# A change to a kernel

A Trainium2 kernel in raw Bass. Each change is traced through the code before it is run; then its result is given, and at the end why.

## The inputs

From the reference program:

~~~python
kernel_name = 'mk_decoder_postln_d1_seqx_r8_4365b9'
~~~

The reference program's inputs, by name, type and shape:

~~~text
x: float32 [8, 128, 128]
ctx_1024: float32 [8, 77, 128]
L0_attn_w_qkv: float32 [128, 3072]
L0_attn_w_conv: float32 [16, 1, 13, 1]
L0_attn_w_fc: float32 [1024, 128]
L0_attn_b_fc: float32 [128]
L0_ffn_gate_w: float32 [128, 8]
L0_ffn_w1: float32 [8, 128, 512]
L0_ffn_b1: float32 [8, 512]
L0_ffn_w2: float32 [8, 512, 128]
L0_ffn_b2: float32 [8, 128]
~~~

## The kernel

This version passes the check below. Parts that the changes do not touch are left out, as marked.

~~~python
from contextlib import ExitStack
import concourse.bass as bass
from concourse import mybir
F32 = mybir.dt.float32
U32 = mybir.dt.uint32
ALU = mybir.AluOpType
ACT = mybir.ActivationFunctionType
AX_X = mybir.AxisListType.X
P = 128
B, N, D = 8, 128, 128
H, DH = 16, 64
M = 32
L = N // M
ITERS = 6
K = 13
S = 77
E, F = 8, 512
FK = F // P
PAIRS = H // 2
HG = H // 4
GROUPS = B * HG
CH = 4
GC = GROUPS // CH
RING = 3
PV_BANKS = (1, 2, 5)
QM_BANKS = (6, 7, 0)
CT_BANKS = (7, 0, 3, 4)
NB = B * N // P + E - 1
EPS = 1e-5
BANK = 512
QKL_BANKS = (6, 7, 0, 1, 4, 5, 6, 7)
WT_BANKS = (4, 5, 0, 1, 6, 7)
GG_VECTOR = (5, 7, 9, 11, 13, 15)
U_VECTOR = (0, 2)
U_SCALAR = (1, 3, 4, 5, 6, 7)
GG_SCALAR = tuple(h for h in range(H) if h not in GG_VECTOR)
ROW = D + 2
NS = 4
LOADS = ((NS, 6), (6, NB))
NO_ROW = 2048.0
W1_SLOTS, B2_SLOTS = 4, 8
HB = B // 2
DE = D + E + 1
ROUND = 1.5 * 2.0 ** 30
EARLY = 4
T_BANKS = (6, 7, 4, 5)
XA_BANK = (6, 4)
def cubic_factors():
    r = 4.0
    for _ in range(60):
        r -= (((r - 7) * r + 15) * r - 13) / ((3 * r - 14) * r + 15)
    return r, r - 7, 13 / r
ROOT, QB, QA = cubic_factors()
def program(nc, x, ctx_in, w_qkv, w_conv, w_fc, b_fc, gate_w, w1, b1, w2, b2, out):
    ctx = ExitStack()
    with ctx:
        def sb(name, shape, dtype=F32):
            return ctx.enter_context(nc.sbuf_tensor(name, shape, dtype))
        def sem(name):
            return ctx.enter_context(nc.semaphore(name))
        banks = ctx.enter_context(nc.psum_tensor("banks", [P, 8, BANK], F32))
        bank = [banks[:, i, :] for i in range(8)]
        ident = sb("ident", [P, P])
        eye_a = sb("eye_a", [P, M])
# ... lines 65 to 68 left out
        WT = sb("WT", [P, 3, PAIRS, D])
        wfc = sb("wfc", [P, PAIRS, D])
        NV = sb("NV", [P, H, D])
        qkl = sb("qkl", [P, PAIRS, 2, B * M])
        GG = sb("GG", [P, B, 2, H, M])
# ... lines 74 to 76 left out
        YT = sb("YT", [P, 2, BANK])
        A2 = sb("A2", [P, GROUPS, M])
        A2T = sb("A2T", [P, GROUPS, M])
        V = sb("V", [P, GROUPS, 2, M])
        MM = sb("MM", [P, GROUPS, 2, M])
        GB = sb("GB", [P, GROUPS, M])
# ... lines 83 to 93 left out
        before = sb("before", [P, P])
# ... lines 95 to 106 left out
        U = gg_flat[:, 4096:8192].rearrange("p (b g d) -> p b g d", b=B, g=HG)
        CT = A1[:].rearrange("p b h m -> p (b h m)").rearrange("p (b g n) -> p b g n", b=B, g=HG)
        W = A2T
        xTr = GB[:].rearrange("p g m -> p (g m)").rearrange("p (b n) -> p b n", b=B)
        R = E3
# ... lines 112 to 133 left out
        Q = WT[:].rearrange("p w a d -> p (w a d)")[:, 0:GROUPS * M].rearrange("p (g m) -> p g m", g=GROUPS)
# ... lines 135 to 137 left out
        zero_done, ident_ready, const_ready = sem("zero_done"), sem("ident_ready"), sem("const_ready")
        taps_zero, taps_rev, taps_ready, xb_ready = (sem("taps_zero"), sem("taps_rev"), sem("taps_ready"),
                                                     sem("xb_ready"))
        ve, ac = sem("vector_step"), sem("scalar_step")
# ... lines 142 to 148 left out
        peak_ready, peak_mm, cinv_ready, c_mm, c_ready = (sem("peak_ready"), sem("peak_mm"), sem("cinv_ready"),
                                                          sem("c_mm"), sem("c_ready"))
        P0_mm, W0_ready = sem("P0_mm"), sem("W0_ready")
        ctxT_mm, ctxT_ready, b1T_ready = sem("ctxT_mm"), sem("ctxT_ready"), sem("b1T_ready")
        NV_mm, NV_ready = sem("NV_mm"), sem("NV_ready")
        sim1_mm, sim1_shift, exp1_done, rsum1, A1_ready = (sem("sim1_mm"), sem("sim1_shift"), sem("exp1_done"),
                                                           sem("rsum1"), sem("A1_ready"))
        sim3_mm, max3_ready, exp3_done, rsum3, attn3_ready = (sem("sim3_mm"), sem("max3_ready"), sem("exp3_done"),
                                                              sem("rsum3"), sem("attn3_ready"))
        E3T_mm, E3T_ready, YT_mm, YT_ready = sem("E3T_mm"), sem("E3T_ready"), sem("YT_mm"), sem("YT_ready")
        R_mm, R_ready = sem("R_mm"), sem("R_ready")
        CT_mm, CT_ready = sem("CT_mm"), sem("CT_ready")
        PV_mm, MM_ready, Q_ready, QM_mm, V_ready = (sem("PV_mm"), sem("MM_ready"), sem("Q_ready"), sem("QM_mm"),
                                                    sem("V_ready"))
        U_mm, U_vector, U_scalar = sem("U_mm"), sem("U_vector"), sem("U_scalar")
        attn_mm, var_ready, std_ready, x1_ready = sem("attn_mm"), sem("var_ready"), sem("std_ready"), sem("x1_ready")
        x1T_mm, x1T_ready, cs_mm, gx_ready, xa_mm = (sem("x1T_mm"), sem("x1T_ready"), sem("cs_mm"), sem("gx_ready"),
                                                     sem("xa_mm"))
        x2_ready, res_ready, gsum_ready, gwc_ready = sem("x2_ready"), sem("res_ready"), sem("gsum_ready"), sem("gwc_ready")
        ctxg_mm, ctxe_ready, nmr_ready = sem("ctxg_mm"), sem("ctxe_ready"), sem("nmr_ready")
        gate_scaled, gate_exp, weight_ready = sem("gate_scaled"), sem("gate_exp"), sem("weight_ready")
        counting_ready, slot_no_ready, chosen_ready, sorted_mm = (sem("counting_ready"), sem("slot_no_ready"),
# ... lines 171 to 182 left out
        w1_in = [sem(f"w1_in{n}") for n in range(W1_SLOTS)]
        b2_in = [sem(f"b2_in{n}") for n in range(B2_SLOTS)]
        rows_stored = [sem("rows_stored0"), sem("rows_stored1")]
        padded = nc.dram_tensor("padded_taps", (H, 2 * P - 1), F32)
        xs_dram = nc.dram_tensor("sorted_tokens", (NB * P, ROW), F32)
        toeplitz = bass.AP(padded, 0, [[1, P], [2 * P - 1, H], [1, N]])
        cols = {}
        at = 0
        for name, n in (("mx2", GROUPS), ("rs2", GROUPS), ("cs", GROUPS), ("rows", GROUPS), ("peak", 2), ("pk", 2),
                        ("prod", 1), ("cinv", 1), ("c", 1), ("mx1", B * H), ("rs1", B * H), ("nm3", B * HG),
                        ("s3", B * HG), ("r3", B * HG), ("bn", 6 * NB), ("mv", 2 * NB), ("sd", NB), ("rstd", NB),
                        ("mhalf", 1), ("pos", 1),
                        ("gmx", B), ("nm", HB), ("grs", B), ("gp", B * E), ("gs", B * E), ("nmr", B), ("gsm", B),
                        ("gm0", (1 + 2 * HB) * E), ("gm1", (1 + 2 * HB) * E), ("tri", E * E),
                        ("nb0", E), ("nb", E), ("start", E), ("base", E), ("cum", 2 * E), ("room", E), ("move", E),
                        ("carry", (1 + HB) * E), ("over", HB * E),
                        ("slots", HB * E), ("slot", B), ("bexp", NB)):
            cols[name] = (at, n)
            at += n
        assert at <= 1440
        def stat(name, lo=0, n=None):
            a, k = cols[name]
            return st[:, a + lo:a + lo + (k if n is None else n)]
        steps = ITERS * CH
        def ring(k):
            return slice(GC * (k % RING), GC * (k % RING) + GC)
        def expert_numbers(engine, lo, hi):
            _, values = nc.values_load_multi_w_load_instructions(expert_u[0:1, lo:hi], engines=[engine], min_val=0,
                                                                 max_val=E - 1)
            return list(values)
        def xa(n):
            return banks[:, XA_BANK[n]:XA_BANK[n] + 2, 0:2 * DE].rearrange("p k (b c) -> p k b c", b=2)
        def xa_of(b):
            return xa(b // HB)[:, b % HB // 2, b % 2, :]
        def slot_rows(t):
            return t.ap().rearrange("(j p) c -> p j c", p=P)
        def GG_stored(h):
            if h in GG_VECTOR:
                return GG_vector, GG_VECTOR.index(h) + 1
            return GG_scalar, GG_SCALAR.index(h) + 1
        def quad(q):
            return slice(M * q, M * (q + 1))
        block = ctx.enter_context(nc.Block())
        @block.sync
        def _(sp):
# ... lines 228 to 233 left out
            sp.dma_start(ctxn[:], ctx_in.rearrange("b s d -> s b d")).then_inc(in_ctx, 16)
            sp.dma_start(bfc, b_fc.rearrange("(a d) -> a d", a=1).broadcast_to([P, D])).then_inc(in_bfc, 16)
            sp.dma_start(b1n, b1.rearrange("e (k p) -> (e k) p", k=FK)).then_inc(in_b1, 16)
            sp.wait_ge(taps_ready, 1)
# ... lines 238 to 245 left out
            def first_weights(j):
                if j >= W1_SLOTS:
                    sp.wait_ge(up_mm, j - W1_SLOTS + 1)
                sp.dma_start(w1b[:, j % W1_SLOTS, :], w1[experts[j], :, :]).then_inc(w1_in[j % W1_SLOTS], 16)
            def second_bias(j):
                if j >= B2_SLOTS:
                    sp.wait_ge(down_read, j - B2_SLOTS + 1)
                sp.dma_start(b2b[:, j % B2_SLOTS, :], b2.rearrange("(a e) d -> a e d", a=1).broadcast_to([P, E, D])[:, experts[j], :]
                             ).then_inc(b2_in[j % B2_SLOTS], 16)
# ... lines 255 to 276 left out
        def _(pool):
# ... lines 278 to 282 left out
            nc.gpsimd.memset(ident[:], 0.0).then_inc(zero_done, 1)
            pool.wait_ge(zero_done, 1)
            nc.gpsimd.affine_select(out=ident[:], in_=ident[:], compare_op=ALU.not_equal, fill=1.0, base=0,
                                    pattern=[[-1, P]], channel_multiplier=1).then_inc(ident_ready, 1)
            nc.gpsimd.memset(tapr[:], 0.0).then_inc(taps_zero, 1)
            nc.gpsimd.memset(ones[:], 1.0).then_inc(const_ready, 1)
            for e in range(E):
                nc.gpsimd.memset(prio[:, e:e + 1], float(E - e)).then_inc(const_ready, 1)
            nc.gpsimd.memset(before[:], 1.0).then_inc(route_const, 1)
            nc.gpsimd.memset(ones_pp[:], 1.0).then_inc(route_const, 1)
            nc.gpsimd.memset(below[:], 0.0).then_inc(route_const, 1)
            for j in range(NB):
                nc.gpsimd.memset(block_no[:, j:j + 1], float(P * j)).then_inc(route_const, 1)
            pool.wait_ge(route_const, 3 + NB)
            nc.gpsimd.affine_select(out=before[:], in_=before[:], compare_op=ALU.is_gt, fill=0.0, base=0,
                                    pattern=[[1, P]], channel_multiplier=-1).then_inc(route_const, 1)
            for e in range(1, E):
                nc.gpsimd.memset(below[:, e, 0:e], 1.0).then_inc(route_const, 1)
            pool.wait_ge(taps_zero, 1)
            pool.wait_ge(in_taps, 16)
            first = P - 1 - K // 2
            nc.gpsimd.tensor_copy(tapr[:, first:first + K], taps[:, ::-1]).then_inc(taps_rev, 1)
            pool.wait_ge(taps_rev, 1)
            nc.gpsimd.tensor_scalar(tapr[:, P - 1:P], tapr[:, P - 1:P], 1.0, None, ALU.add).then_inc(taps_ready, 1)
            pool.wait_ge(ident_ready, 1)
            for q in range(4):
                eye = ident[quad(q), quad(q)]
                nc.gpsimd.tensor_scalar(eye_a[quad(q), :], eye, QA, None, ALU.mult).then_inc(const_ready, 1)
            pool.wait_ge(const_ready, 1 + E + 4)
            nc.gpsimd.tensor_copy(res[:, 0:D], ident[:]).then_inc(res_ready, 1)
            nc.gpsimd.memset(res[:, DE:2 * DE], 0.0).then_inc(res_ready, 1)
            nc.gpsimd.memset(res[:, DE - 1:DE], 1.0 / D).then_inc(res_ready, 1)
            pool.wait_ge(xT_ready, 2)
            nc.gpsimd.tensor_copy(xTr, xT[:].rearrange("p (b n) -> p b n", b=B)[:, :, ::-1]).then_inc(xTr_ready, 1)
            pool.wait_ge(in_bfc, 16)
            nc.gpsimd.tensor_tensor(xb[:], x_sb[:], bfc.unsqueeze(1).broadcast_to([P, B, D]), ALU.add
                                    ).then_inc(xb_ready, 1)
            pool.wait_ge(c_ready, 1)
            for n in range(2):
                nc.gpsimd.tensor_scalar(V[:, 16 * n:16 * n + 16, 1, :], A2[:, 16 * n:16 * n + 16], stat("c"), None,
                                        ALU.mult).then_inc(W0_ready, 1)
            for b in range(B):
                pool.wait_ge(rsum3, b + 1)
                nc.gpsimd.tensor_tensor(E3[:, b], E3[:, b], stat("r3", HG * b, HG).unsqueeze(2)
                                        .broadcast_to([P, HG, N]), ALU.mult).then_inc(attn3_ready, 1)
                pool.wait_ge(rsum1, b + 1)
                nc.gpsimd.tensor_tensor(A1[:, b], A1[:, b], stat("rs1", H * b, H).unsqueeze(2)
                                        .broadcast_to([P, H, M]), ALU.mult).then_inc(A1_ready, 1)
            pool.wait_ge(QM_mm, steps)
            nc.gpsimd.memset(xs, 0.0).then_inc(xs_zero, 1)
            pool.wait_ge(counting_ready, 1)
            for n in range(NS):
                nc.gpsimd.tensor_scalar(slot_no[:, P * n:P * n + P], counting[:], float(P * n), None, ALU.add
                                        ).then_inc(slot_no_ready, 1)
            pool.wait_ge(pos_ready, 1)
            for b in range(B):
                nc.gpsimd.tensor_scalar(x2e[:, b, D + 1:ROW], stat("pos"), float(N * b) - NO_ROW, None, ALU.add
                                        ).then_inc(number_ready, 1)
            pool.wait_ge(minus_half, 1)
            def deviation(n):
                lo = HB * (n % 2)
                pool.wait_ge(var_ready, n + 1)
                nc.gpsimd.tensor_tensor(stat("rstd", lo, HB), stat("sd", lo, HB), stat("mhalf").broadcast_to([P, HB]),
                                        ALU.pow).then_inc(std_ready, 1)
            def sort_rows(n, lo, hi):
                pool.wait_ge(x2_ready, hi)
                pool.wait_ge(weight_ready, n + 1)
                pool.wait_ge(slot_ready, n + 1)
                for b in range(lo, hi):
                    nc.gpsimd.indirect_dma_start(out=xs_dram.ap(),
                                                 out_offset=bass.IndirectOffsetOnAxis(slot_u[:, b:b + 1], 0),
                                                 in_=x2e[:, b, :], in_offset=None).then_inc(xs_sent, 16)
            for n in range(3):
                deviation(n)
            pool.wait_ge(xs_cleared, 16)
            pool.wait_ge(number_ready, B)
            sort_rows(0, 0, 1)
            deviation(3)
            sort_rows(0, 1, HB)
            sort_rows(1, HB, B)
            def slot_deviation(j):
                pool.wait_ge(slot_var, j + 1)
                nc.gpsimd.tensor_tensor(stat("rstd", j, 1), stat("sd", j, 1), stat("mhalf"), ALU.pow
                                        ).then_inc(slot_rstd, 1)
            slot_deviation(0)
            for j in range(NB):
                if j + 1 < NB:
                    slot_deviation(j + 1)
                pool.wait_ge(number_ready, B + 1 + sum(j >= lo for lo, _ in LOADS))
                pool.wait_ge(ys_ready, j + 1)
                nc.gpsimd.indirect_dma_start(out=out.rearrange("b n d -> (b n) d"),
                                             out_offset=bass.IndirectOffsetOnAxis(number_u[:, j:j + 1], 0),
# ... lines 375 to 377 left out
        def _(pe):
# ... lines 379 to 385 left out
            def weights_transposed(pairs):
                for m in pairs:
                    n = m // 4
                    i = tr(bank[WT_BANKS[n]][:, P * (m % 4):P * (m % 4) + P], wqkv[:, P * m:P * m + P], ident[:])
                if m % 4 == 3:
                    i.then_inc(WT_mm, 1)
# ... lines 392 to 396 left out
            def landmarks(p):
                if p == 2:
                    pe.wait_ge(xT_ready, 2)
                if p == 4:
                    pe.wait_ge(WT_ready, 2)
                if p >= 6:
                    pe.wait_ge(qkl_even if p % 2 == 0 else qkl_odd, 1)
                for w in range(2):
                    i = mm(bank[QKL_BANKS[p]][:, 256 * w:256 * w + 256], wqkv[:, 1024 * w + P * p:1024 * w + P * p + P],
                           xl, start=True, stop=True)
                i.then_inc(qkl_mm, 1)
            def sim2(hg):
                pe.wait_ge(qkl_even, hg + 1)
                pe.wait_ge(qkl_odd, hg + 1)
                for b in range(B):
                    for h in range(4 * hg, 4 * hg + 4):
                        k = slice(DH * (h % 2), DH * (h % 2) + DH)
                        c = ((b % 4) * HG + hg) * M
                        i = mm(bank[2 + b // 4][quad(h % 4), c:c + M], qkl[k, h // 2, 0, M * b:M * b + M],
                               qkl[k, h // 2, 1, M * b:M * b + M], start=True, stop=True)
                    if hg == HG - 1 and b % 4 == 3:
                        i.then_inc(sim2_mm, 1)
# ... lines 419 to 442 left out
            def peaks():
                pe.wait_ge(peak_ready, 1)
                for w in range(2):
                    i = tr(bank[3][0:1, P * w:P * w + P], stat("peak", w, 1), ident[:])
                i.then_inc(peak_mm, 1)
            def scale():
                pe.wait_ge(const_ready, 1)
                pe.wait_ge(cinv_ready, 1)
                mm(bank[3][:, 256:257], ones[:], stat("cinv")[0:1, :], start=True, stop=True).then_inc(c_mm, 1)
            def head_values(n, first, second):
                for p in range(4 * n, 4 * n + 4):
                    for w in range(2):
                        k = slice(DH * w, DH * w + DH)
                        c = P * (p % 4)
                        i = mm(bank[second if w else first][:, c:c + P], WT[k, 2, p, :], wfc[k, p, :],
                               start=True, stop=True)
                i.then_inc(NV_mm, 1)
            def first_contexts():
                for b in range(4):
                    i = tr(bank[0][:, S * b:S * b + S], ctxn[:, b, :], ident[0:S, 0:S])
                i.then_inc(ctxT_mm, 1)
            def small_transposes():
                for b in range(4, B):
                    tr(bank[7][:, S * (b % 4):S * (b % 4) + S], ctxn[:, b, :], ident[0:S, 0:S])
                tr(bank[7][:, 4 * S:4 * S + E * FK], b1n, ident[0:E * FK, 0:E * FK])
                pe.wait_ge(route_const, 3 + NB + E)
                pe.wait_ge(in_gate, 16)
                mm(bank[7][:, BANK - P - E:BANK - P], ones_pp[:], gw[:], start=True, stop=True)
                mm(bank[7][:, BANK - P:BANK], ones_pp[:], before[:], start=True, stop=True).then_inc(ctxT_mm, 1)
            def squares(n):
                for g in range(16 * n, 16 * n + 16):
                    for q in range(4):
                        t = A2T[quad(q), g, :]
                        i = mm(bank[3 + n][quad(q), M * (g % 16):M * (g % 16) + M], t, t, start=True, stop=True)
                i.then_inc(P0_mm, 1)
            def first_of(k, n, q):
                g = GC * (k % RING) + n
                return mm(bank[PV_BANKS[k % RING]][quad(q), 64 * n:64 * n + 64], V[quad(q), g, 0, :], V[quad(q), g],
                          start=True, stop=True)
            def second_of(k, n, q):
                g = GC * (k % RING) + n
                return mm(bank[QM_BANKS[k % RING]][quad((q + 2) % 4), 64 * n:64 * n + 64], Q[quad(q), g, :],
                          MM[quad(q), g], start=True, stop=True)
            def first_product(k):
                for n in range(GC):
                    for q in range(4):
                        i = first_of(k, n, q)
                i.then_inc(PV_mm, 1)
            def both_products(k):
                for n in range(GC):
                    for q in range(4):
                        i = first_of(k + 2, n, q)
                    for q in range(4):
                        j = second_of(k, n, q)
                i.then_inc(PV_mm, 1)
                j.then_inc(QM_mm, 1)
            def convolution(b):
                for h in range(H):
                    i = mm(bank[CT_BANKS[b % 4]][quad(h % 4), N * (h // 4):N * (h // 4) + N], A1[:, b, h, :], Tt[:, h, :],
                           start=True, stop=True)
                i.then_inc(CT_mm, 1)
# ... lines 504 to 513 left out
            for s in range(B + 5):
# ... lines 515 to 525 left out
                               xT[:, N * s:N * s + N], start=True, stop=True)
                    i.then_inc(sim3_mm, 1)
                if s == 0:
                    scale()
                    pe.wait_ge(NV_ready, 1)
                    pe.wait_ge(in_b1, 16)
                    small_transposes()
                if s == 1:
                    pe.wait_ge(A2T_ready, 1)
                    pe.wait_ge(c_ready, 1)
                    squares(0)
                if s == 2:
                    pe.wait_ge(ctxT_ready, 1)
                    head_values(1, 0, 4)
                if s == 3:
                    pe.wait_ge(NV_ready, 2)
                    squares(1)
                    pe.wait_ge(b1T_ready, 1)
                if 3 <= s < B + 3:
# ... lines 545 to 557 left out
                if s >= 5:
                    b = s - 5
                    pe.wait_ge(YT_ready, b + 1)
                    if b < 2:
                        pe.wait_ge(V_ready, 2 * (b + 1))
                    if b >= 2:
                        pe.wait_ge(R_ready, b - 1)
# ... lines 565 to 568 left out
                if s == B + 1:
                    pe.wait_ge(sim1_shift, B)
                    pe.wait_ge(V_ready, 2)
                    pe.wait_ge(W0_ready, 1)
                    first_product(0)
# ... lines 574 to 586 left out
            with pe.Fori(1, steps // RING + 1) as r:
                for i in range(RING):
                    pe.wait_ge(V_ready, RING * r + i)
                    pe.wait_ge(Q_ready, 1).then_inc(Q_ready, -1)
                    both_products(i)
            def U_stored(b):
                if b in U_VECTOR:
                    return U_vector, U_VECTOR.index(b) + 1
                return U_scalar, U_SCALAR.index(b) + 1
            def values(b):
                if b == 3:
                    pe.wait_ge(CT_ready, B)
                if b >= 4:
                    pe.wait_ge(*U_stored(b - 4))
                for g in range(HG):
                    for q in range(4):
                        i = mm(bank[b % 4][quad(q), D * g:D * g + D], W[quad(q), HG * b + g, :],
                               R[quad(q), b, g, :], start=True, stop=True)
                i.then_inc(U_mm, 1)
            def attention_output(b):
                pe.wait_ge(*U_stored(b))
                for g in range(HG):
                    i = mm(bank[4 + b // 4][:, D * (b % 4):D * (b % 4) + D], CT[:, b, g, :], U[:, b, g, :],
                           start=(g == 0), stop=(g == HG - 1))
                if b % 4 == 3:
                    i.then_inc(attn_mm, 1)
            halves = (range(0, B // 2), range(B // 2, B))
            pe.wait_ge(V_ready, steps + CH)
            pe.wait_ge(R_ready, B)
            for b in halves[0]:
# ... lines 617 to 623 left out
            def transposed(src, ready, n, done):
                for b in halves[n]:
                    pe.wait_ge(ready, b + 1)
                    i = tr(bank[n][:, N * (b % 4):N * (b % 4) + N], src[:, b, :], ident[:])
                i.then_inc(done, 1)
            def context_scores(n):
                pe.wait_ge(x1T_ready, n + 1)
                for b in halves[n]:
                    i = mm(bank[2 + n][0:S, N * (b % 4):N * (b % 4) + N], ctxT[:, b, :], xTn[:, N * b:N * b + N],
                           start=True, stop=True)
                i.then_inc(cs_mm, 1)
            def context_gates():
                pe.wait_ge(ctxT_ready, 2)
                pe.wait_ge(gwc_ready, 1)
                pe.wait_ge(res_ready, 3)
                for b in range(B):
                    i = mm(bank[0][0:S, (E + 1) * b:(E + 1) * (b + 1)], ctxT[:, b, :], gwm, start=True, stop=True)
                i.then_inc(ctxg_mm, 1)
            def residual(n, lo=0, hi=HB):
                for b in halves[n][lo:hi]:
                    at, w = DE * (b % 2), DE * (2 - b % 2)
                    mm(bank[XA_BANK[n] + b % HB // 2][:, at:at + w], xTn[:, N * b:N * b + N], res[:, 0:w],
                       start=(b % 2 == 0), stop=False)
            def context_values(n):
                pe.wait_ge(gx_ready, n + 1)
                pe.wait_ge(ctxe_ready, 1)
                for b in halves[n]:
                    i = mm(xa_of(b), gx[:, b, :], ctxe[:, b, :], start=False, stop=(b % 2 == 1))
                i.then_inc(xa_mm, 1)
            width = (1 + HB) * E
            def earlier_half():
                for b in range(HB):
                    mm(bank[1][:, 0:width], ones_pp[:],
                       stat("gm0", (HB + b) * E, E).unsqueeze(1).broadcast_to([P, 1 + HB, E]), start=(b == 0), stop=False)
                pe.wait_ge(carry_ready, 1)
                mm(bank[1][:, 0:width], ones[:], stat("carry")[0:1, :], start=False, stop=False)
            def ranks(n):
                pe.wait_ge(sel_ready, n + 1)
                mm(bank[n][:, 0:width], before[:], stat(f"gm{n}", HB * E, width), start=(n == 0), stop=False)
                for k in range(1, 1 + HB):
                    i = mm(bank[n][:, 0:width], ones_pp[:], stat(f"gm{n}", (HB - k) * E, width),
                           start=False, stop=(k == HB))
                i.then_inc(rank_mm, 1)
            def sorted_cleared():
                pe.wait_ge(xs_zero, 1)
                pe.wait_ge(number_ready, B)
                for n in range(2):
                    mm(bank[2 + n][:, 0:2 * ROW], ones[:], xs[0:1, 0:2, :], start=True, stop=False)
            def sorted_rows(n):
                pe.wait_ge(weight_ready, n + 1)
                for b in halves[n]:
                    pe.wait_ge(x2_ready, b + 1)
                    pe.wait_ge(chosen_ready, b + 1)
                    for j in range(NS):
                        i = mm(bank[2 + j // 2][:, ROW * (j % 2):ROW * (j % 2) + ROW], chosen[b][:, P * j:P * j + P],
                               x2e[:, b, :], start=False, stop=(b == B - 1 and j % 2 == 1))
                        if b == B - 1 and j % 2 == 1:
                            i.then_inc(sorted_mm, 1)
            def keep_busy(n):
                for _ in range(n):
                    mm(bank[2][:, 0:P], ones_pp[:], ident[:], start=True, stop=True)
# ... lines 685 to 704 left out
            def tokens_transposed(j):
                if j < NS:
                    pe.wait_ge(rows_stored[j // 2], 1)
                else:
                    pe.wait_ge(xs_loaded[sum(j >= lo for lo, _ in LOADS[1:])], 16)
                    pe.wait_ge(xsT_ready, j - 1)
                tr(bank[T_BANKS[j] if j < NS else 6 + j % 2][:, 0:P], xs[:, j, 0:D], ident[:]).then_inc(xsT_mm, 1)
            def down(j):
                pe.wait_ge(h_ready, FK * (j + 1))
                if j >= 2:
                    pe.wait_ge(down_read, j - 1)
                for k in range(FK):
                    i = mm(bank[4 + j % 2][:, 0:D], hT[:, j % 3, P * k:P * k + P], w2s[:, experts[j], k, :],
                           start=(k == 0), stop=(k == FK - 1))
                i.then_inc(down_mm, 1)
# ... lines 720 to 744 left out
        def _(act):
# ... lines 746 to 748 left out
            def weights_transposed(n):
                act.wait_ge(WT_mm, n + 1)
                nc.scalar.copy(WT[:, n // 2, 4 * (n % 2):4 * (n % 2) + 4, :],
                               bank[WT_BANKS[n]][:].rearrange("p (a d) -> p a d", a=4)).then_inc(WT_ready, 1)
# ... lines 753 to 757 left out
            for n in range(2, 6):
                weights_transposed(n)
                if n in (4, 5):
                    i = n - 4
                    act.wait_ge(sim2_shift, i + 1)
                    nc.scalar.activation(A2[:, 16 * i:16 * i + 16], A2[:, 16 * i:16 * i + 16], ACT.Exp,
                                         scale=DH ** -0.5 / L / L).then_inc(sim2_exp, 1)
            for h in GG_SCALAR:
                act.wait_ge(GG_mm, h + 1)
                nc.scalar.copy(GG[:, :, :, h, :].rearrange("p b w m -> p w b m"),
                bank[(4 + h) % 8][:].rearrange("p (w b m) -> p w b m", w=2, b=B)).then_inc(GG_scalar, 1)
            def head_values(n, first, second):
                act.wait_ge(NV_mm, n + 1)
                nc.scalar.copy(NV[:, 8 * n:8 * n + 8:2, :], bank[first][:].rearrange("p (a d) -> p a d", a=4)
                               ).then_inc(ac, 1)
                nc.scalar.copy(NV[:, 8 * n + 1:8 * n + 8:2, :], bank[second][:].rearrange("p (a d) -> p a d", a=4)
                               ).then_inc(NV_ready, 1)
            def contexts(n):
                act.wait_ge(ctxT_mm, n + 1)
                nc.scalar.copy(ctxT[:, 4 * n:4 * n + 4, :],
                               bank[7 * n][:, 0:4 * S].rearrange("p (a s) -> p a s", a=4)).then_inc(ctxT_ready, 1)
            def small_transposes():
                contexts(1)
                nc.scalar.copy(counting[:], bank[7][:, BANK - P:BANK]).then_inc(counting_ready, 1)
                nc.scalar.mul(gwc, bank[7][:, BANK - P - E:BANK - P], -1.0 / D).then_inc(gsum_ready, 1)
                nc.scalar.copy(b1T[:], bank[7][:, 4 * S:4 * S + E * FK]).then_inc(b1T_ready, 1)
            def first_P(n):
                act.wait_ge(P0_mm, n + 1)
                act.wait_ge(c_ready, 1)
                nc.scalar.activation(V[:, 16 * n:16 * n + 16, 0, :],
                                     bank[3 + n][:].rearrange("p (g m) -> p g m", g=16),
                                     ACT.Copy, scale=stat("c")).then_inc(V_ready, 2)
            head_values(0, 4, 7)
            contexts(0)
            for s in range(B + 5):
                if 4 <= s < B + 4:
                    act.wait_ge(YT_mm, s - 3)
                    nc.scalar.copy(YT[:, (s - 4) % 2, :], bank[0][:]).then_inc(YT_ready, 1)
                if s < B:
                    act.wait_ge(sim1_shift, s + 1)
                    nc.scalar.activation(A1[:, s], A1[:, s], ACT.Exp, scale=DH ** -0.5 / L).then_inc(exp1_done, 1)
                    act.wait_ge(max3_ready, s + 1)
                    for g in range(HG):
# ... lines 801 to 813 left out
                    nc.scalar.copy(R[:, b], bank[3 + b % 2][:].rearrange("p (g d) -> p g d", g=HG)).then_inc(R_ready, 1)
            for b in range(B):
                act.wait_ge(CT_mm, b + 1)
                nc.scalar.copy(CT[:, b], bank[CT_BANKS[b % 4]][:].rearrange("p (g n) -> p g n", g=HG)).then_inc(CT_ready, 1)
            for k in range(steps):
                act.wait_ge(QM_mm, k + 1)
                ps = bank[QM_BANKS[k % RING]][:].rearrange("p (g w m) -> p g w m", g=GC, w=2)
                if k >= steps - CH:
                    c = k % CH
                    nc.scalar.mul(W[:, GC * c:GC * c + GC, :], ps[:, :, 1, :], 0.25).then_inc(V_ready, 1)
                else:
                    act.wait_ge(MM_ready, k + 2)
                    nc.scalar.mul(V[:, ring(k + CH)], ps, 0.25).then_inc(V_ready, 1)
            def values(b):
                act.wait_ge(U_mm, b + 1)
                nc.scalar.copy(U[:, b], bank[b % 4][:].rearrange("p (g d) -> p g d", g=HG)).then_inc(U_scalar, 1)
            def transposed(n, done, ready):
                act.wait_ge(done, n + 1)
                nc.scalar.copy(xTn[:, BANK * n:BANK * n + BANK], bank[n][:]).then_inc(ready, 1)
            def context_gelu(n):
                act.wait_ge(cs_mm, n + 1)
                nc.scalar.activation(gx[:, 4 * n:4 * n + 4, :], bank[2 + n][0:S, :].rearrange("p (b n) -> p b n", b=4),
                                     ACT.Gelu_apprx_tanh).then_inc(gx_ready, 1)
# ... lines 837 to 841 left out
            def second_norm(n):
                for b in range(HB * n, HB * n + HB):
                    nc.scalar.activation(x2[:, b, :], xa_of(b)[:, 0:D], ACT.Identity, bias=stat("nmr", b, 1),
                                         scale=stat("rstd", b, 1)).then_inc(x2_ready, 1)
            def gate_weights(n):
                act.wait_ge(gate_scaled, n + 1)
                gs = stat("gs", HB * E * n, HB * E)
                nc.scalar.activation(gs, gs, ACT.Exp).then_inc(gate_exp, 1)
# ... lines 850 to 857 left out
            def squares():
                act.wait_ge(gates_read, 2)
                nc.scalar.mul(stat("nm").rearrange("p (k b) -> p k b", k=2), xa(1)[:, :, :, DE - 1], -1.0).then_inc(ac, 1)
                act.wait_ge(ac, 3)
                for b in range(HB, B):
                    i = nc.scalar.activation(x2[:, b, :], xa_of(b)[:, 0:D], ACT.Square, bias=stat("nm", b - HB, 1),
                                             accum_out=stat("sd", b, 1))
                    i.then_inc(squares_ready, 1)
# ... lines 866 to 875 left out
            def tokens_transposed(j):
                act.wait_ge(xsT_mm, j + 1)
                nc.scalar.copy(xsT[:, j, :], bank[T_BANKS[j] if j < NS else 6 + j % 2][:, 0:P]).then_inc(xsT_ready, 1)
            act.wait_ge(xs_cleared, 16)
            act.wait_ge(sorted_mm, 1)
# ... lines 881 to 899 left out
        def _(dve):
            v = nc.vector
            count = [0]
            def step(ins):
                ins.then_inc(ve, 1)
                count[0] += 1
            def settle():
                dve.wait_ge(ve, count[0])
# ... lines 908 to 922 left out
            for i in range(2):
# ... lines 924 to 929 left out
                v.tensor_tensor(A2[:, g], A2[:, g], stat("rs2", 16 * i, 16).unsqueeze(2).broadcast_to([P, 16, M]),
                                ALU.mult).then_inc(A2_ready, 1)
            def GG_copy(h):
                dve.wait_ge(GG_mm, h + 1)
                v.tensor_copy(GG[:, :, :, h, :].rearrange("p b w m -> p w b m"),
                              bank[(4 + h) % 8][:].rearrange("p (w b m) -> p w b m", w=2, b=B)
                              ).then_inc(GG_vector, 1)
# ... lines 937 to 952 left out
            step(v.tensor_tensor(stat("prod")[0:1, :], stat("pk", 0, 1)[0:1, :], stat("pk", 1, 1)[0:1, :], ALU.mult))
            settle()
            v.reciprocal(stat("cinv")[0:1, :], stat("prod")[0:1, :]).then_inc(cinv_ready, 1)
            for s in range(B + 3):
                if s == 1:
# ... lines 958 to 960 left out
                if s < B:
                    ps = bank[1 + s % 2][:].rearrange("p (h m) -> p h m", h=H)
                    dve.wait_ge(sim1_mm, s + 1)
                    step(v.tensor_reduce(stat("mx1", H * s, H), ps, AX_X, ALU.max))
                    dve.wait_ge(sim3_mm, s + 1)
                    step(v.tensor_reduce(stat("nm3", HG * s, HG),
                                         bank[5 + s % 2][:].rearrange("p (g n) -> p g n", g=HG), AX_X, ALU.max))
                    settle()
                    v.tensor_tensor(A1[:, s], ps, stat("mx1", H * s, H).unsqueeze(2).broadcast_to([P, H, M]),
                                    ALU.subtract).then_inc(sim1_shift, 1)
                    v.tensor_scalar(stat("nm3", HG * s, HG), stat("nm3", HG * s, HG), -DH ** -0.5 / L, None,
                                    ALU.mult).then_inc(max3_ready, 1)
                if s == 0:
                    dve.wait_ge(c_mm, 1)
                    v.tensor_copy(stat("c"), bank[3][:, 256:257]).then_inc(c_ready, 1)
                if 3 <= s:
                    b = s - 3
                    dve.wait_ge(E3T_mm, b + 1)
                    if b >= 2:
                        dve.wait_ge(YT_mm, b - 1)
                    v.tensor_copy(E3T[:, b % 2, :], bank[7][:]).then_inc(E3T_ready, 1)
                if 1 <= s < B + 1:
                    b = s - 1
                    dve.wait_ge(exp3_done, HG * (b + 1))
                    v.reciprocal(stat("r3", HG * b, HG), stat("s3", HG * b, HG)).then_inc(rsum3, 1)
                    dve.wait_ge(exp1_done, b + 1)
                    step(v.tensor_reduce(stat("rs1", H * b, H), A1[:, b], AX_X, ALU.add))
                    settle()
                    v.reciprocal(stat("rs1", H * b, H), stat("rs1", H * b, H)).then_inc(rsum1, 1)
            dve.wait_ge(route_const, 3 + NB + 1)
            step(v.tensor_reduce(stat("pos"), before[:], AX_X, ALU.add))
            settle()
            v.tensor_scalar(stat("pos"), stat("pos"), -1.0, float(N - 1), ALU.mult, ALU.add).then_inc(pos_ready, 1)
            dve.wait_ge(const_ready, 1 + E + 4)
            for k in range(steps):
                g = ring(k)
                if k >= CH:
                    dve.wait_ge(V_ready, k + 1)
                else:
                    dve.wait_ge(V_ready, 2 * (k // 2 + 1))
                    dve.wait_ge(W0_ready, k // 2 + 1)
                step(v.scalar_tensor_tensor(out=GB[:, g], in0=V[:, g, 0, :], scalar=QB,
                                            in1=eye_a[:].unsqueeze(1).broadcast_to([P, GC, M]),
                                            op0=ALU.mult, op1=ALU.add))
                dve.wait_ge(PV_mm, k + 1)
                if k >= RING:
                    dve.wait_ge(QM_mm, k - RING + 1)
                pv = bank[PV_BANKS[k % RING]]
                v.scalar_tensor_tensor(out=MM[:, g].rearrange("p g w m -> p (g w m)"),
                                       in0=V[:, g].rearrange("p g w m -> p (g w m)"), scalar=ROOT,
                                       in1=pv[:], op0=ALU.mult, op1=ALU.subtract).then_inc(MM_ready, 1)
                if k == 0:
                    settle()
                    dve.wait_ge(MM_ready, 1)
                    dve.wait_ge(V_ready, CH)
                    dve.wait_ge(W0_ready, 2)
                    step(v.tensor_copy(V[:, ring(RING)], V[:, GC * RING:GC * RING + GC]))
                settle()
                v.tensor_tensor(Q[:, g, :], GB[:, g], pv[:].rearrange("p (g w m) -> p g w m", g=GC, w=2)[:, :, 0, :],
                                ALU.add).then_inc(Q_ready, 1)
            for b in U_VECTOR:
                dve.wait_ge(U_mm, b + 1)
                v.tensor_copy(U[:, b], bank[b % 4][:].rearrange("p (g d) -> p g d", g=HG)).then_inc(U_vector, 1)
            def variance(n, rows):
                lo = HB * (n % 2)
                for b in range(lo, lo + HB):
                    step(v.bn_stats(stat("bn", 6 * b, 6), rows(b)))
                settle()
                for b in range(lo, lo + HB):
                    step(v.bn_aggr(stat("mv", 2 * b, 2), stat("bn", 6 * b, 6)))
                settle()
                v.tensor_scalar(stat("sd", lo, HB), mean_var(lo)[:, :, 1], EPS, None, ALU.add).then_inc(var_ready, 1)
            def mean_var(lo):
                return stat("mv", 2 * lo, 2 * HB).rearrange("p (b w) -> p b w", w=2)
            def first_norm(n):
                lo = HB * n
                dve.wait_ge(attn_mm, n + 1)
                step(v.tensor_tensor(y[:, lo:lo + HB, :], xb[:, lo:lo + HB, :],
                                     bank[4 + n][:].rearrange("p (b d) -> p b d", b=HB), ALU.add))
                settle()
                variance(n, lambda b: y[:, b, :])
                dve.wait_ge(std_ready, n + 1)
                for b in range(lo, lo + HB):
                    v.tensor_scalar(x1[:, b, :], y[:, b, :], stat("mv", 2 * b, 1), stat("rstd", b, 1),
                                    ALU.subtract, ALU.mult).then_inc(x1_ready, 1)
            he = [P, HB, E]
            def half(name, n, k=1):
                return stat(name, HB * k * n, HB * k)
            def grid(a):
                return a.rearrange("p (b e) -> p b e", e=E)
# ... lines 1051 to 1068 left out
            def second_variance():
                variance(2, lambda b: xa_of(b)[:, 0:D])
            def squares_scaled():
                dve.wait_ge(squares_ready, HB)
                v.tensor_scalar(half("sd", 1), half("sd", 1), 1.0 / D, EPS, ALU.mult, ALU.add).then_inc(var_ready, 1)
            def shift_and_scale(n):
                dve.wait_ge(std_ready, 3 + n)
                v.tensor_tensor(grid(half("gs", n, E)), grid(half("gp", n, E)),
                                half("rstd", n).unsqueeze(2).broadcast_to(he), ALU.mult).then_inc(gate_scaled, 1)
                if n == 0:
                    v.scalar_tensor_tensor(out=half("nmr", 0), in0=mean_var(0)[:, :, 0], scalar=-1.0,
                                           in1=half("rstd", 0), op0=ALU.mult, op1=ALU.mult).then_inc(nmr_ready, 1)
                else:
                    v.tensor_tensor(half("nmr", 1), stat("nm"), half("rstd", 1), ALU.mult).then_inc(nmr_ready, 1)
            def token_weights(n):
                dve.wait_ge(gate_exp, n + 1)
                step(v.tensor_reduce(half("grs", n), grid(half("gs", n, E)), AX_X, ALU.add))
                settle()
                v.reciprocal(x2e[:, HB * n:HB * n + HB, D], half("grs", n)).then_inc(weight_ready, 1)
            ee = [P, E, E]
            tri = grid(stat("tri"))
            def blocks_needed(n, out):
                step(v.tensor_scalar(stat(out), bank[n][:, HB * E:HB * E + E], (P - 1) / 2, ROUND, ALU.add, ALU.add))
                settle()
                step(v.scalar_tensor_tensor(out=tri, in0=stat(out).unsqueeze(1).broadcast_to(ee), scalar=-ROUND,
                                            in1=below[:], op0=ALU.add, op1=ALU.mult))
                settle()
            def slots_of(n):
                slots = grid(stat("slots"))
                settle()
                step(v.tensor_tensor(slots, slots, grid(stat(f"gm{n}", HB * E, HB * E)), ALU.mult))
                settle()
                step(v.tensor_reduce(half("slot", n), slots, AX_X, ALU.add))
                settle()
                v.tensor_copy(slot_u[:, HB * n:HB * n + HB], half("slot", n)).then_inc(slot_ready, 1)
# ... lines 1104 to 1134 left out
            def first_experts():
                held = stat("mx1", 0, EARLY * E)[0:1, :].rearrange("p (j e) -> p j e", j=EARLY)
                settle()
                step(v.tensor_tensor(held, stat("cum", 0, E)[0:1, :].unsqueeze(1).broadcast_to([1, EARLY, E]),
                                     block_no[:, 0:EARLY].unsqueeze(2).broadcast_to([1, EARLY, E]), ALU.is_le))
                settle()
                step(v.tensor_reduce(stat("bexp", 0, EARLY)[0:1, :], held, AX_X, ALU.add))
                settle()
                v.tensor_scalar(expert_u[:, 0:EARLY], stat("bexp", 0, EARLY)[0:1, :], float(E - 1), None, ALU.min
                                ).then_inc(expert_ready, 1)
            def other_experts():
# ... lines 1146 to 1161 left out
                settle()
                v.tensor_scalar(expert_u[:, EARLY:], bexp, float(E - 1), None, ALU.min).then_inc(expert_ready, 1)
            def choose(lo, hi):
                for b in range(lo, hi):
                    v.tensor_scalar(chosen[b], slot_no, stat("slot", b, 1), None, ALU.is_equal).then_inc(chosen_ready, 1)
            dve.wait_ge(xb_ready, 1)
            first_norm(0)
# ... lines 1169 to 1186 left out
            def with_bias(j):
                dve.wait_ge(down_mm, j + 1)
                dve.wait_ge(b2_in[j % B2_SLOTS], 16 * (j // B2_SLOTS + 1))
                if j >= 4:
                    dve.wait_ge(ys_ready, j - 3)
                v.tensor_tensor(yt[:, j % 4, :], bank[4 + j % 2][:, 0:D], b2b[:, j % B2_SLOTS, :], ALU.add
                                ).then_inc(down_read, 1)
            def numbers_taken(lo, hi):
                v.tensor_scalar(number_u[:, lo:hi], xs[:, lo:hi, D + 1], NO_ROW, None, ALU.add).then_inc(number_ready, 1)
            def normed(j):
                dve.wait_ge(slot_rstd, j + 1)
                v.tensor_scalar(ys[:, j, :], yt[:, j % 4, :], stat("mv", 2 * j, 1), stat("rstd", j, 1),
                                ALU.subtract, ALU.mult).then_inc(ys_ready, 1)
# ... lines 1200 to 1224 left out
INS = ["x", "ctx_1024", "L0_attn_w_qkv", "L0_attn_w_conv", "L0_attn_w_fc", "L0_attn_b_fc", "L0_ffn_gate_w",
       "L0_ffn_w1", "L0_ffn_b1", "L0_ffn_w2", "L0_ffn_b2"]
def kernel(**inputs):
# ... lines 1228 to 1232 left out
    for name in INS:
        a = np.ascontiguousarray(inputs[name])
        arrays["in_" + name] = a
        args.append(nc.dram_tensor("in_" + name, a.shape, mybir.dt.from_np(a.dtype), kind="ExternalInput").ap())
    args.append(nc.dram_tensor("out_x", (B, N, D), F32, kind="ExternalOutput").ap())
# ... lines 1238 to 1241 left out
~~~

## The check

Each version is built for the chip and then run in the instruction-level simulator with its race detector on. The run must end, and the outputs must be finite and agree with the reference within bounds. A version can fail by a data race, a semaphore race, a deadlock, NaN or inf, wrong values, a read of memory that it has not written, or a refusal by the build. The simulator fills memory that was never written with NaN and refuses most reads of bytes that still belong to an earlier tile. The race detector takes semaphore waits and drains, with what follows from them, as order. Queue order serves between TensorE's matmuls and transposes, except in the row-tile case below; on another engine it does not order a compute instruction's write after an earlier compute instruction's read, whatever the distance. It also counts as data races, when nothing orders them, two engines on one PSUM bank and 32-partition quadrant, reads included; two matmuls from different row tiles of one tiling mode into one bank and quadrant; and two Pool instructions in which different Q7 cores both read or both write the same 16 partitions, the cores being counted from each operand's start partition. A wait on an engine's compute instruction covers its earlier compute instructions. Most reads of SBUF or PSUM bytes last written under another tensor's name are refused, padding included.

## Change 1, to the kernel above

~~~diff
--- before.py
+++ after.py
@@ -51,6 +51,7 @@
         r -= (((r - 7) * r + 15) * r - 13) / ((3 * r - 14) * r + 15)
     return r, r - 7, 13 / r
 ROOT, QB, QA = cubic_factors()
+ROOT_S, ONE_S, STEP_S = ROOT / QB, QA / QB ** 2, 0.25 * QB ** 3
 def program(nc, x, ctx_in, w_qkv, w_conv, w_fc, b_fc, gate_w, w1, b1, w2, b2, out):
     ctx = ExitStack()
     with ctx:
@@ -158,6 +159,7 @@
         E3T_mm, E3T_ready, YT_mm, YT_ready = sem("E3T_mm"), sem("E3T_ready"), sem("YT_mm"), sem("YT_ready")
         R_mm, R_ready = sem("R_mm"), sem("R_ready")
         CT_mm, CT_ready = sem("CT_mm"), sem("CT_ready")
+        GB_ready = sem("GB_ready")
         PV_mm, MM_ready, Q_ready, QM_mm, V_ready = (sem("PV_mm"), sem("MM_ready"), sem("Q_ready"), sem("QM_mm"),
                                                     sem("V_ready"))
         U_mm, U_vector, U_scalar = sem("U_mm"), sem("U_vector"), sem("U_scalar")
@@ -189,7 +191,7 @@
         cols = {}
         at = 0
         for name, n in (("mx2", GROUPS), ("rs2", GROUPS), ("cs", GROUPS), ("rows", GROUPS), ("peak", 2), ("pk", 2),
-                        ("prod", 1), ("cinv", 1), ("c", 1), ("mx1", B * H), ("rs1", B * H), ("nm3", B * HG),
+                        ("prod", 1), ("cinv", 1), ("c", 1), ("cs0", 1), ("mx1", B * H), ("rs1", B * H), ("nm3", B * HG),
                         ("s3", B * HG), ("r3", B * HG), ("bn", 6 * NB), ("mv", 2 * NB), ("sd", NB), ("rstd", NB),
                         ("mhalf", 1), ("pos", 1),
                         ("gmx", B), ("nm", HB), ("grs", B), ("gp", B * E), ("gs", B * E), ("nmr", B), ("gsm", B),
@@ -307,7 +309,7 @@
             pool.wait_ge(ident_ready, 1)
             for q in range(4):
                 eye = ident[quad(q), quad(q)]
-                nc.gpsimd.tensor_scalar(eye_a[quad(q), :], eye, QA, None, ALU.mult).then_inc(const_ready, 1)
+                nc.gpsimd.tensor_scalar(eye_a[quad(q), :], eye, ONE_S, None, ALU.mult).then_inc(const_ready, 1)
             pool.wait_ge(const_ready, 1 + E + 4)
             nc.gpsimd.tensor_copy(res[:, 0:D], ident[:]).then_inc(res_ready, 1)
             nc.gpsimd.memset(res[:, DE:2 * DE], 0.0).then_inc(res_ready, 1)
@@ -328,6 +330,16 @@
                 pool.wait_ge(rsum1, b + 1)
                 nc.gpsimd.tensor_tensor(A1[:, b], A1[:, b], stat("rs1", H * b, H).unsqueeze(2)
                                         .broadcast_to([P, H, M]), ALU.mult).then_inc(A1_ready, 1)
+            for k in range(steps):
+                if k >= CH:
+                    pool.wait_ge(V_ready, k + 1)
+                else:
+                    pool.wait_ge(V_ready, 2 * (k // 2 + 1))
+                if k >= RING:
+                    pool.wait_ge(MM_ready, k - RING + 2)
+                P_part = V[:, GC * k:GC * k + GC, 0, :] if k < CH else V[:, ring(k), 0, :]
+                nc.gpsimd.tensor_tensor(GB[:, ring(k)], P_part, eye_a[:].unsqueeze(1).broadcast_to([P, GC, M]), ALU.add
+                                        ).then_inc(GB_ready, 1)
             pool.wait_ge(QM_mm, steps)
             nc.gpsimd.memset(xs, 0.0).then_inc(xs_zero, 1)
             pool.wait_ge(counting_ready, 1)
@@ -532,7 +544,7 @@
                     small_transposes()
                 if s == 1:
                     pe.wait_ge(A2T_ready, 1)
-                    pe.wait_ge(c_ready, 1)
+                    pe.wait_ge(c_ready, 2)
                     squares(0)
                 if s == 2:
                     pe.wait_ge(ctxT_ready, 1)
@@ -783,10 +795,10 @@
                 nc.scalar.copy(b1T[:], bank[7][:, 4 * S:4 * S + E * FK]).then_inc(b1T_ready, 1)
             def first_P(n):
                 act.wait_ge(P0_mm, n + 1)
-                act.wait_ge(c_ready, 1)
+                act.wait_ge(c_ready, 2)
                 nc.scalar.activation(V[:, 16 * n:16 * n + 16, 0, :],
                                      bank[3 + n][:].rearrange("p (g m) -> p g m", g=16),
-                                     ACT.Copy, scale=stat("c")).then_inc(V_ready, 2)
+                                     ACT.Copy, scale=stat("cs0")).then_inc(V_ready, 2)
             head_values(0, 4, 7)
             contexts(0)
             for s in range(B + 5):
@@ -820,10 +832,11 @@
                 ps = bank[QM_BANKS[k % RING]][:].rearrange("p (g w m) -> p g w m", g=GC, w=2)
                 if k >= steps - CH:
                     c = k % CH
-                    nc.scalar.mul(W[:, GC * c:GC * c + GC, :], ps[:, :, 1, :], 0.25).then_inc(V_ready, 1)
+                    nc.scalar.mul(W[:, GC * c:GC * c + GC, :], ps[:, :, 1, :], STEP_S).then_inc(V_ready, 1)
                 else:
                     act.wait_ge(MM_ready, k + 2)
-                    nc.scalar.mul(V[:, ring(k + CH)], ps, 0.25).then_inc(V_ready, 1)
+                    act.wait_ge(GB_ready, k + 2)
+                    nc.scalar.mul(V[:, ring(k + CH)], ps, STEP_S).then_inc(V_ready, 1)
             def values(b):
                 act.wait_ge(U_mm, b + 1)
                 nc.scalar.copy(U[:, b], bank[b % 4][:].rearrange("p (g d) -> p g d", g=HG)).then_inc(U_scalar, 1)
@@ -973,6 +986,7 @@
                 if s == 0:
                     dve.wait_ge(c_mm, 1)
                     v.tensor_copy(stat("c"), bank[3][:, 256:257]).then_inc(c_ready, 1)
+                    v.tensor_scalar(stat("cs0"), bank[3][:, 256:257], 1.0 / QB, None, ALU.mult).then_inc(c_ready, 1)
                 if 3 <= s:
                     b = s - 3
                     dve.wait_ge(E3T_mm, b + 1)
@@ -999,23 +1013,23 @@
                 else:
                     dve.wait_ge(V_ready, 2 * (k // 2 + 1))
                     dve.wait_ge(W0_ready, k // 2 + 1)
-                step(v.scalar_tensor_tensor(out=GB[:, g], in0=V[:, g, 0, :], scalar=QB,
-                                            in1=eye_a[:].unsqueeze(1).broadcast_to([P, GC, M]),
-                                            op0=ALU.mult, op1=ALU.add))
                 dve.wait_ge(PV_mm, k + 1)
                 if k >= RING:
                     dve.wait_ge(QM_mm, k - RING + 1)
                 pv = bank[PV_BANKS[k % RING]]
                 v.scalar_tensor_tensor(out=MM[:, g].rearrange("p g w m -> p (g w m)"),
-                                       in0=V[:, g].rearrange("p g w m -> p (g w m)"), scalar=ROOT,
+                                       in0=V[:, g].rearrange("p g w m -> p (g w m)"), scalar=ROOT_S,
                                        in1=pv[:], op0=ALU.mult, op1=ALU.subtract).then_inc(MM_ready, 1)
                 if k == 0:
                     settle()
                     dve.wait_ge(MM_ready, 1)
                     dve.wait_ge(V_ready, CH)
                     dve.wait_ge(W0_ready, 2)
+                    dve.wait_ge(GB_ready, 1)
                     step(v.tensor_copy(V[:, ring(RING)], V[:, GC * RING:GC * RING + GC]))
-                settle()
+                if k == 0:
+                    settle()
+                dve.wait_ge(GB_ready, k + 1)
                 v.tensor_tensor(Q[:, g, :], GB[:, g], pv[:].rearrange("p (g w m) -> p g w m", g=GC, w=2)[:, :, 0, :],
                                 ALU.add).then_inc(Q_ready, 1)
             for b in U_VECTOR:
~~~

### Trace

1. The hunks in order.
 - Constants: ROOT_S = ROOT/QB, ONE_S = QA/QB², STEP_S = 0.25·QB³.
 - New semaphore GB_ready.
 - New one-wide column cs0 in st.
 - eye_a (Pool) is filled with ONE_S instead of QA.
 - New Pool loop of 24 trips: reads V and eye_a, writes GB, waits V_ready and MM_ready, increments GB_ready.
 - PE squares(0) waits c_ready 2.
 - ACT first_P waits c_ready 2 and scales by cs0.
 - ACT ring loop multiplies by STEP_S and also waits GB_ready k+2.
 - DVE writes cs0 from bank 3 and increments c_ready again.
 - DVE iteration drops its GB instruction, uses ROOT_S, waits GB_ready 1 before the copy at k=0 and GB_ready k+1 before Q, and keeps the last settle() only at k=0.

2. Algebra. With P = V[..,0] and W = V[..,1], the old step is MM = ROOT·V − P·V, Q = P² + QB·P + QA, result 0.25·Q·MM. Let p = P/QB and leave W unscaled. Then p² + p + ONE_S = (P² + QB·P + QA)/QB² = Q/QB². The W half of MM is (ROOT/QB)W − PW/QB = MM_W/QB; the P half is MM_P/QB². The products are Q·MM_W/QB³ and Q·MM_P/QB⁴. Times 0.25·QB³ they give W' exactly and P'/QB. The invariant holds, so `W = A2T` gets the unscaled W at k ≥ 20.

3. Start value. P0 was c·A2·A2ᵀ. Now `scale=stat("cs0")`, with cs0 = c·(1/QB), gives P0/QB. The Pool W0 instruction still uses stat("c"), so W stays unscaled. ROOT is near 4.13, QB near −2.87, ONE_S near 0.38, STEP_S near −5.9: no overflow and no new cancellation. Rounding changes in the last bits only. The expert choice is discrete, so a near tie could flip; nothing printed suggests one.

4. Column budget, with NB = 15 and GROUPS = 32. The first four are 128; peak, pk, prod, cinv, c bring 135; cs0 136; mx1 and rs1 392; nm3, s3, r3 488; bn 578; mv 608; sd and rstd 638; mhalf and pos 640; gmx, nm, grs 660; gp and gs 788; nmr and gsm 804; gm0 and gm1 948; tri 1012; nb0, nb, start, base 1044; cum 1060; room and move 1076; carry 1116; over 1148; slots 1180; slot 1188; bexp 1203. `assert at <= 1440` holds.

5. Does the second read of bank[3][:, 256:257] meet a PE write? PE's next write to bank 3 is squares(0), behind `pe.wait_ge(c_ready, 2)`. Before it PE fills the s=1 score banks 2 and 6, and bank 7. ACT reads bank 3 first in first_P, also after c_ready 2. Pool waits c_ready 1 and reads only column c, written by the first increment. Both increments come from DVE in queue order, so a value of 1 has one meaning.

6. Legality of the Pool instruction. GB[:, ring(k)] is [P, 8, 32], P_part is [P, 8, 32] and eye_a broadcast is [P, 8, 32], all fp32 in SBUF. The Trainium skill (GPSIMD Engine Reference) bars Pool from PSUM, and PSUM is not touched. The cs0 instruction on DVE has one PSUM input and an immediate, which is allowed.

7. Are eye_a bytes visible to the right Q7 cores? They are written from start partitions 0, 32, 64, 96, hence those from 32, 64 and 96 by other cores than those that read with start 0. The Trainium skill's GPSIMD page says consecutive Pool instructions are no barrier between cores. `pool.wait_ge(const_ready, 1 + E + 4)` follows the four writes and precedes the new loop; the total of 13 needs all of them. V's W0 writes, the xTr write and GB all start at partition 0, so cores match.

8. GB aliases xTr. Could Pool overwrite it while PE still reads? The lines using xTr are left out. The reversed copy feeds the landmark-score product by its layout; DVE waits `sim1_mm, s + 1` through 8 before rsum1 reaches 8, and Pool waits `rsum1, b + 1` at b=7 before the loop. The old DVE write rested on the same sim1_mm count of 8. The new write may start before DVE's s=9 and 10 trips, which concern E3T and YT_mm. YT needs x with tokens on partitions, and xTr has features there, so no printed line points to such a reader.

9. Pool loop by hand.
 - k=0: waits V_ready 2, reads V[0:8], writes GB[0:8].
 - k=1: reads V[8:16].
 - k=2: V_ready 4, reads V[16:24].
 - k=3: V_ready 4 and MM_ready 2, reads V[24:32], the original chunk 3, and writes GB[0:8]. ring slices span 0:24, so V[24:32] is not overwritten by ACT.
 - k=4: V_ready 5 (ACT step 0), MM_ready 3, reads V[8:16], which ACT step 0 filled through ring(4).
 - k=23: V_ready 24 (ACT step 19), MM_ready 22, slot 2, filled through ring(23).

10. Is the GB write at k=3 ordered after DVE's Q(0) read? MM_ready 2 is MM(1), queued after Q(0), and a wait on a compute instruction covers its engine's earlier compute instructions. At k=12, MM_ready 11 is MM(10), after Q(9), the reader of slot 0. The count fits every trip.

11. V slots written by ACT. Step k writes ring(k+4), the slot of chunk k+1. Readers are GB(k+1), closed by `act.wait_ge(GB_ready, k + 2)`; MM(k+1), closed by MM_ready k+2; and PE's first product, closed through PV_mm before that MM. Step 2 writes V[0:8] with GB_ready 4 and MM_ready 4. Step 19 needs GB_ready 21 of 24.

12. The k=0 copy writes V[0:8]. Its earlier readers are MM(0) (MM_ready 1), PE's first_product(0) (PV_mm 1) and Pool's GB(0) (`dve.wait_ge(GB_ready, 1)`). Sources carry V_ready 4 and W0_ready 2. MM(3) later reads the copy, and the kept settle() at k=0 waits for it.

13. What did the removed settle() for k ≥ 1 protect? Only DVE's own GB write before Q. GB_ready k+1 replaces it across engines. The copy is the only other counted step and is settled. PE's first_of(3) runs in both_products(1), after Q_ready, whose first increment is queued after the copy.

14. Cycle search. GB(k) needs MM(k−2) and ACT step k−4. Q(k) needs GB(k), and MM(k) needs PV(k) and QM(k−3). ACT step k needs QM(k), MM(k+1) and GB(k+1). GB(k+1) needs ACT step k−3 and MM(k−1), both earlier; MM(k+1) needs PV(k+1), issued in both_products(k−1), and QM(k−2). Every dependency goes backwards. Pool used to stall on QM_mm 24 at this point anyway, so none of its later work is delayed into a cycle, and its A1 and E3 work precedes the loop.

15. Semaphore increments: GB_ready comes only from Pool, MM_ready only from DVE, V_ready only from ACT. Q_ready keeps its decrement scheme, with DVE's Q still behind the same PV_mm and QM_mm waits. Later reuse of GB or V after QM_mm 24 follows Q(23), which follows GB(23).

16. Weighing. The riskiest new access is Pool's GB write over slots DVE still reads, closed by `pool.wait_ge(MM_ready, k - RING + 2)`; next comes the early read of V against ACT and the copy, closed by the GB_ready waits. The rescaling is exact in algebra. What remains is an unseen reader of xTr or a routing tie. The forecast is that the version passes.

Verdict before the run: it passes the check (chance of passing: 88 in 100).

### Result

The version passed the check. It also gave the right result on a Trainium2 chip.

## Why change 1 passed

A near version failed with a data race:

~~~text
RaceCondition: Single-core race (core 0)
WRITE(V) without proper synchronization with prior op READ(V) which is Pool instruction #79, but this WRITE is only synchronized with Pool instructions through #77.
Prior Instruction I-495 :  PL TensorTensor wait:S[V_ready]>=2 out=[dt.float32@GB_set:[[1024, 128], [1, 256]]] in=[dt.float32@V_set:[[2048, 128], [64, 8], [1, 32]], dt.float32@eye_a_set:[[32, 128], [0, 8], [1, 32]]] op=AluOpType.add  update:S[GB_ready]++1
Current Instruction I-4036 : DVE TensorCopy wait:S[W0_ready]>=2 out=[dt.float32@V_set:[[2048, 128], [1, 512]]] in=[dt.float32@V_set+1536:[[2048, 128], [1, 512]]]  update:S[vector_step]++1
~~~

From that version to this one:

~~~diff
--- before.py
+++ after.py
@@ -1026,5 +1026,8 @@
                     dve.wait_ge(V_ready, CH)
                     dve.wait_ge(W0_ready, 2)
+                    dve.wait_ge(GB_ready, 1)
                     step(v.tensor_copy(V[:, ring(RING)], V[:, GC * RING:GC * RING + GC]))
+                if k == 0:
+                    settle()
                 dve.wait_ge(GB_ready, k + 1)
                 v.tensor_tensor(Q[:, g, :], GB[:, g], pv[:].rearrange("p (g w m) -> p g w m", g=GC, w=2)[:, :, 0, :],
~~~

The weak place is the copy at k=0. The change moves the GB sum to Pool, so Pool's first trip reads `V[:, GC * k:GC * k + GC, 0, :]`, that is V[0:8]. DVE then overwrites the same slots with `step(v.tensor_copy(V[:, ring(RING)], V[:, GC * RING:GC * RING + GC]))`. While DVE computed GB itself, its own `settle()` before the copy covered that read. Now only `dve.wait_ge(GB_ready, 1)` does.

The near version lacks that line. Its message names the pair: I-495, the Pool add reading V on `V_ready>=2` and raising GB_ready, and I-4036, the DVE copy from offset 1536. The DVE write was ordered only through Pool #77, while the read is #79. Its `dve.wait_ge(GB_ready, k + 1)` stood after the copy, too late. The rule, from the message and the stated check: a write needs a semaphore path after another engine's earlier read.

The differing lines also add a second `settle()`, which holds MM(3)'s read of the copied slots behind the copy. A version lacking only that line was not run.

Later trips are held by `pool.wait_ge(MM_ready, k - RING + 2)`: at k=3 it asks for 2, the increment of MM(1), queued after Q(0), the last reader of GB[0:8].

The trace in hindsight. The forecast was right. Step 12 decided it: it lists the copy's earlier readers, Pool's GB(0) among them, and closes that one with `dve.wait_ge(GB_ready, 1)`, the line the near version lacked. Steps 9 to 11 close the remaining GB and V reuse. The recount gives 1203 columns, MM_ready 22 and V_ready 24 at k=23, and GB_ready 21 at ACT step 19, as written. 

Step 8 rested on left-out lines for the readers of xTr, and step 5 partly on left-out PE lines around squares(0). Step 3 guessed that no routing tie flips. The simulator pass settles these doubts for the check, and the right result on the chip shows no wrong routing in that run.

To carry over. When an instruction that reads a buffer moves to another engine, look for every later write to that buffer, on the old engine and on any other, one-off copies included, and check that something that orders it after the moved instruction, such as a wait on its semaphore, stands before the write rather than only before the use of its result.
